# A change to a kernel

A Trainium2 kernel in raw Bass. Each change is traced through the code before it is run; then its result is given, and at the end why.

## The inputs

The reference program's inputs, by name, type and shape:

~~~text
x: float32 [16, 128, 256]
ctx_2048: float32 [16, 128, 256]
mask_BxS2_ff1: float32 [16, 128]
L0_attn_Wq: float32 [256, 256]
L0_attn_bq: float32 [256]
L0_attn_Bq: float32 [16, 256]
L0_attn_Aq: float32 [256, 16]
L0_attn_Wk: float32 [256, 256]
L0_attn_bk: float32 [256]
L0_attn_Bk: float32 [16, 256]
L0_attn_Ak: float32 [256, 16]
L0_attn_Wv: float32 [256, 256]
L0_attn_bv: float32 [256]
L0_attn_Bv: float32 [16, 256]
L0_attn_Av: float32 [256, 16]
L0_attn_Wo: float32 [256, 256]
L0_attn_bo: float32 [256]
L0_attn_Bo: float32 [16, 256]
L0_attn_Ao: float32 [256, 16]
L0_xattn_ssm_kernel: float32 [16, 256]
L0_xattn_D: float32 [16]
L0_ffn_W: float32 [256, 256]
L0_ffn_gate_w: float32 [8, 256]
L0_ffn_A: float32 [8, 16, 256]
L0_ffn_B: float32 [8, 256, 16]
L1_attn_W_K: float32 [16, 128, 256]
L1_attn_W_Q: float32 [16, 128, 256]
L1_attn_W_V: float32 [16, 128, 256]
L1_attn_W_O: float32 [256, 2048]
L1_xattn_Wq: float32 [256, 256]
L1_xattn_bq: float32 [256]
L1_xattn_Wk: float32 [256, 256]
L1_xattn_bk: float32 [256]
L1_xattn_Wv: float32 [256, 256]
L1_xattn_bv: float32 [256]
L1_xattn_Wqf: float32 [64, 16]
L1_xattn_Wkf: float32 [64, 16]
L1_xattn_Wo: float32 [256, 256]
L1_xattn_bo: float32 [256]
L1_ffn_sim_matrix: float32 [256, 32]
L1_ffn_gates: float32 [32]
L1_ffn_w_q: float32 [32, 64, 256]
L1_ffn_w_k: float32 [32, 64, 256]
L1_ffn_w_v: float32 [32, 64, 256]
L1_ffn_o_weights: float32 [32, 64, 256]
~~~

## The kernel

This version passes the check below. Parts that the changes do not touch are left out, as marked.

~~~python
from contextlib import ExitStack
import concourse.bass as bass
from concourse import mybir
F32 = mybir.dt.float32
F32R = mybir.dt.float32r
ALU = mybir.AluOpType
ACT = mybir.ActivationFunctionType
AX = mybir.AxisListType.X
P = 128
NB = 16
G = 4
NG = NB // G
D = 256
DC = D // P
GT = G * P
# ... lines 16 to 44 left out
class Norm:
    def __init__(self, pr, ctx):
        nc = pr.nc
        self.nc, self.pr = nc, pr
        sb = lambda n, shape, dt: ctx.enter_context(nc.sbuf_tensor(f"norm_{n}", shape, dt))
# ... lines 50 to 53 left out
        self.xT = (sb("xT_hi", [P, DC, GT], F32R), sb("xT_lo", [P, DC, GT], F32R))
# ... lines 55 to 63 left out
        self.base, self.split_base, self.banks = stage * NG, split_stages * NG, banks
# ... lines 65 to 71 left out
    def vector_stats(self, dve, it):
# ... lines 73 to 83 left out
        nc.vector.tensor_scalar(self.rstd[:], self.meanvar[:, :, 1], EPS, None, ALU.add).then_inc(self.s_var, 1)
# ... lines 85 to 108 left out
    def vector_lo(self, dve, it):
        for c in range(DC):
            dve.wait_ge(self.s_hi, DC * (self.done(it) - 1) + c + 1)
            self.nc.vector.tensor_tensor(self.xT[1][:, c, :], self.banks[c][:, :],
                                         self.xT[0][:, c, :].bitcast(F32), ALU.subtract).then_inc(self.s_lo, 1)
def stage_lora_attention(pr):
    nc, io, x, banks = pr.nc, pr.io, pr.x, pr.banks
    H, HD, R = 16, 16, 16
    RG = 4
# ... lines 118 to 121 left out
    with ExitStack() as ctx:
        sb = lambda n, shape, dt=F32: ctx.enter_context(nc.sbuf_tensor(f"la_{n}", shape, dt))
# ... lines 124 to 150 left out
        v_ps, v_ok = sem("v_in_psum"), sem("v_ready")
# ... lines 152 to 155 left out
        o_ps, x_ok = sem("out_in_psum"), sem("x_updated")
# ... lines 157 to 187 left out
        def _(pool):
# ... lines 189 to 194 left out
            def add_bias(it):
                pool.wait_ge(norm.s_xn, norm.done(it))
                nc.gpsimd.tensor_tensor(x[:, bass.ds(it * G, G), :], x[:, bass.ds(it * G, G), :],
                                        out_bias[:].unsqueeze(1).to_broadcast([P, G, D]), ALU.add).then_inc(xb_ok, 1)
# ... lines 199 to 208 left out
        def _(pe):
            xT = norm.xT
            def q_or_k(it, n, done):
                for m in range(DC):
                    if n == 0:
                        pe.wait_ge(norm.s_lo, DC * norm.split(it))
                        pe.wait_ge(v_ok, it * 2 + m + 1)
# ... lines 216 to 231 left out
            def scores(it, u):
                for s in range(4):
                    for d in range(2):
# ... lines 235 to 237 left out
                        rows = slice(32 * r, 32 * r + 32)
# ... lines 239 to 244 left out
            def turn(it, u):
                pe.wait_ge(exp_ok, RG + it * U + u + 1)
# ... lines 247 to 250 left out
            def weigh(it, u):
# ... lines 252 to 255 left out
                for s in range(4):
                    at = (j * H + head(r, s)) * P
# ... lines 258 to 261 left out
            def turn_o(it, j, last):
                pe.wait_ge(av_ok, BASE + it * G + j + 1)
                pe.wait_ge(ot_lo, ONE + it * G + j)
                if not last and j in (1, 2):
                    pe.wait_ge((v_ok, k_ok)[j - 1], (it + 1) * 2 + 1)
# ... lines 267 to 270 left out
            def project(it, j, last):
                pe.wait_ge(ot_lo, ONE + it * G + j + 1)
                pe.wait_ge(x_ok, ONE + it * G + j)
                if not last and j in (1, 2):
                    pe.wait_ge((v_ok, k_ok)[j - 1], (it + 1) * 2 + 2)
# ... lines 276 to 279 left out
            def group(it, last):
                for u in range(U + 3):
# ... lines 282 to 300 left out
                    if u == T_TURN:
                        pe.wait_ge(x_ok, ONE + it * G + 1)
# ... lines 303 to 305 left out
                    if u == T_Q:
                        pe.wait_ge(x_ok, ONE + it * G + 2)
# ... lines 308 to 339 left out
        def _(act):
# ... lines 341 to 350 left out
            def keep_v(it):
                for half in range(2):
                    act.wait_ge(v_ps, it * 2 + half + 1)
                    for jj in range(2):
                        for m in range(DC):
                            at = ((2 * half + jj) * H + 8 * m) * P
# ... lines 357 to 360 left out
                    last.then_inc(v_ok, 1)
            def exps(it, u):
# ... lines 363 to 366 left out
                if r == 0:
                    act.wait_ge(av_ok, BASE + it * G + u // RG - 1)
# ... lines 369 to 391 left out
            act.sem_inc(exp_ok, RG)
            for m, n in enumerate(ORDER):
                act.wait_ge(w_f32, m + 1)
                nc.scalar.copy(w[0][:, n], w_raw[:, n]).then_inc(w_hi, 1)
# ... lines 396 to 407 left out
        def _(dve):
# ... lines 409 to 415 left out
            def row_max(it, u, chain):
                n = it * U + u
                dve.wait_ge(s_ps, n + 1)
                dve.wait_ge(exp_ok, RG + n - 1)
# ... lines 420 to 429 left out
            def normalise(it, j, chain):
                dve.wait_ge(exp_ok, RG + it * U + (j + 1) * RG)
                chain.done(nc.vector.reciprocal(rsum[:, j % 2, :], sums[:, j % 2, :]))
                dve.wait_ge(av_ps, BASE + it * U + (j + 1) * RG)
# ... lines 434 to 438 left out
            def group(it, last):
                chain = Chain(dve, chain_s, it, U + G)
                chain.n = 2
                for u in range(U + 3):
# ... lines 443 to 458 left out
                    if j is not None:
# ... lines 460 to 462 left out
                        nc.vector.tensor_tensor(x[:, it * G + j, :], b_p[1][:, 0:D], x[:, it * G + j, :],
                                                ALU.add).then_inc(x_ok, 1)
                    if last:
                        if u == T_STATS:
                            dve.wait_ge(x_ok, ONE + G)
# ... lines 468 to 492 left out
            for m, n in enumerate(ORDER):
                dve.wait_ge(w_ps, m + 1)
                nc.vector.scalar_tensor_tensor(w_raw[:, n], b_s[n][:, :].rearrange("p (c o) -> p c o", c=DC),
                                               LORA, w_raw[:, n], ALU.mult, ALU.add).then_inc(w_f32, 1)
# ... lines 497 to 503 left out
            nc.vector.tensor_tensor(out_bias[:], b_t[:, 0:D], out_bias[:], ALU.add).then_inc(bias_ok, 1)
# ... lines 505 to 519 left out
def conv_products(pr, eng, i, distances=range(1, CONV_C)):
    own = conv_input(pr, i)
    for d in distances:
        last = eng.tensor_tensor(pr.kk[:, :, :, OFF[d]:OFF[d] + CONV_C - d], own[:, :, :, 0:CONV_C - d],
                                 own[:, :, :, d:CONV_C], ALU.mult)
    return last
def conv_squares(pr, eng, i):
    own = conv_input(pr, i)
# ... lines 528 to 532 left out
def stage_long_conv(pr):
    nc, io, x, banks = pr.nc, pr.io, pr.x, pr.banks
    H, C = CONV_H, CONV_C
# ... lines 536 to 542 left out
    with ExitStack() as ctx:
        sb = lambda n, shape, dt=F32: ctx.enter_context(nc.sbuf_tensor(f"lc_{n}", shape, dt))
# ... lines 545 to 547 left out
        xT = sb("xT", [P, DC, GT])
# ... lines 549 to 554 left out
        yq_ok, slot_ps, x_ok = sem("yq_ready"), sem("slot_turned"), sem("x_updated")
# ... lines 556 to 581 left out
        def _(pe):
# ... lines 583 to 610 left out
            def group(i, first, last):
                if not last:
                    conv(i + 1)
                if not first:
                    pe.wait_ge(x_ok, i * G)
# ... lines 616 to 625 left out
        def _(act):
# ... lines 627 to 647 left out
            nc.scalar.copy(pr.le_w[0], pr.le_w32[:]).then_inc(pr.le_hi, 1)
            nc.scalar.copy(pr.le_u[0][:], pr.le_u32[:]).then_inc(pr.le_hi, 1)
# ... lines 650 to 658 left out
        def _(dve):
            def add_sums(i):
                dve.wait_ge(slot_ps, (i + 1) * C)
                for j in range(G):
                    nc.vector.tensor_tensor(x[:, i * G + j, :], b_x[j // 2][:, (j % 2) * D:(j % 2) * D + D],
                                            x[:, i * G + j, :], ALU.add).then_inc(x_ok, 1)
            def group(i, first, last):
# ... lines 666 to 671 left out
                if last:
                    dve.wait_ge(x_ok, G)
# ... lines 674 to 693 left out
def stage_lora_experts(pr):
    nc, io, x, banks = pr.nc, pr.io, pr.x, pr.banks
    E, R, TOP, ALPHA = 8, 16, 2, 16.0
# ... lines 697 to 699 left out
    with ExitStack() as ctx:
        sb = lambda n, shape, dt=F32: ctx.enter_context(nc.sbuf_tensor(f"le_{n}", shape, dt))
# ... lines 702 to 713 left out
        hT = (sb("hT_hi", [P, 2, G * P], F32R), sb("hT_lo", [P, 2, G * P], F32R))
        RING = 4
        raw = [sb(f"raw{n}", [P, WIDE_CHUNK]) for n in range(RING)]
        p_ps, main_ok, h_ok = sem("proj_in_psum"), sem("main_added"), sem("h_kept")
        d_ok, e_ok, hw_ok = sem("logits_ready"), sem("exps_ready"), sem("hw_ready")
        h_ps, h_hi, h_lo = sem("hT_in_psum"), sem("hT_hi_ready"), sem("hT_ready")
        o_ps, x_ok = sem("out_in_psum"), sem("x_updated")
# ... lines 721 to 728 left out
        def _(sp):
            for n, (m, at) in enumerate(pieces):
                if n >= RING:
                    sp.wait_ge(wide_lo, n - RING + 1)
                sp.dma_start(raw[n % RING][:], io["wide_w"][m, :, at:at + WIDE_CHUNK]).then_inc(wide_in[n % RING], 16)
        @block.gpsimd
        def _(pool):
            def low_parts(first, last):
                for n in range(first, last):
                    m, at = pieces[n]
# ... lines 739 to 748 left out
        def _(pe):
# ... lines 750 to 761 left out
            def turn(it):
# ... lines 763 to 767 left out
                last.then_inc(h_ps, 1)
            turn(0)
            for it in range(NG):
# ... lines 771 to 775 left out
                for j in range(G):
                    pe.wait_ge(x_ok, it * G + j + 1)
# ... lines 778 to 780 left out
        def _(act):
            def high_parts(first, last):
                for n in range(first, last):
                    m, at = pieces[n]
                    act.wait_ge(wide_in[n % RING], 16 * (n // RING + 1))
                    nc.scalar.copy(pr.wide[m][0][:, at:at + WIDE_CHUNK], raw[n % RING][:]).then_inc(wide_hi, 1)
            for it in range(NG):
# ... lines 788 to 790 left out
                for j in range(G):
                    act.wait_ge(p_ps, it * G + j + 1)
                    nc.scalar.copy(h[:, it * G + j, :], b_o[j][:, D:D + E * R]).then_inc(h_ok, 1)
# ... lines 794 to 796 left out
            for it in range(NG):
                if it == T_TURN:
                    norm.scalar_hi(act, NG)
                act.wait_ge(h_ps, it + 1)
                if it >= 2:
                    act.wait_ge(o_ps, (it - 1) * G)
                nc.scalar.copy(hT[0][:, it % 2], b_h[it % 2][:, :]).then_inc(h_hi, 1)
# ... lines 804 to 806 left out
        def _(dve):
            def keep(it):
                for j in range(G):
                    dve.wait_ge(h_ok, it * G + j + 1)
                    nc.vector.tensor_tensor(x[:, it * G + j, :], b_o[j][:, 0:D], x[:, it * G + j, :], ALU.add)
                    nc.vector.tensor_copy(logit[:, bass.ds(it * G + j, 1), :],
                                          b_o[j][:, D + E * R:W].unsqueeze(1)).then_inc(main_ok, 1)
            dve.sem_inc(main_ok, G)
            dve.sem_inc(x_ok, G)
# ... lines 816 to 843 left out
            def weigh(it):
                nc.vector.tensor_tensor(
# ... lines 846 to 848 left out
                    .to_broadcast([P, G * E, R]), ALU.mult).then_inc(hw_ok, 1)
# ... lines 850 to 854 left out
            dve.wait_ge(h_ps, 1)
            weigh(1)
            low(0)
            for it in range(NG):
                if it + 2 < NG:
                    dve.wait_ge(h_ps, it + 2)
# ... lines 861 to 865 left out
                for j in range(G):
                    dve.wait_ge(o_ps, it * G + j + 1)
                    nc.vector.tensor_tensor(x[:, it * G + j, :], b_o[j][:, 0:D], x[:, it * G + j, :],
                                            ALU.add).then_inc(x_ok, 1)
                if it == 0:
                    dve.wait_ge(x_ok, G + G)
# ... lines 872 to 876 left out
def stage_wide_attention(pr):
    nc, io, x, banks = pr.nc, pr.io, pr.x, pr.banks
    H, HD = 16, 128
# ... lines 880 to 882 left out
    with ExitStack() as ctx:
        sb = lambda n, shape, dt=F32: ctx.enter_context(nc.sbuf_tensor(f"wa_{n}", shape, dt))
# ... lines 885 to 887 left out
        xT = norm.xT
        wq, wk, wv = [tuple(t[:].rearrange("p (c n) -> p c n", c=DC) for t in pr.wide[n]) for n in range(3)]
        wo = tuple(t[:].rearrange("p (h n) -> p h n", h=H) for t in pr.wide[3])
# ... lines 891 to 902 left out
        v_ps, v_ok = sem("v_in_psum"), sem("v_ready")
# ... lines 904 to 908 left out
        o_ps, x_ok = sem("out_in_psum"), sem("x_updated")
# ... lines 910 to 924 left out
        def _(pool):
            def normalise(n, s):
                pool.wait_ge(r_ok, BASE + n + 1)
                nc.gpsimd.tensor_tensor(prob[:, s], prob[:, s], rsum[:, s, :].unsqueeze(2).to_broadcast([P, G, P]),
                                        ALU.mult).then_inc(prob_ok, 1)
# ... lines 930 to 941 left out
        def _(pe):
# ... lines 943 to 950 left out
            def project_q(n, h, v_before):
                cols = slice(h * HD, (h + 1) * HD)
                pe.wait_ge(q_ok, BASE + n)
                pe.wait_ge(v_ok, BASE + v_before)
# ... lines 955 to 968 left out
            def values(n, unit, q_before):
                g, j = divmod(unit, G)
                pe.wait_ge(q_ok, BASE + q_before)
                pe.wait_ge(v_ok, BASE + n)
# ... lines 973 to 983 left out
            def weigh(it, h):
# ... lines 985 to 987 left out
                pe.wait_ge(v_ok, BASE + it * H + G * (g + 1))
# ... lines 989 to 993 left out
            def project(it, h):
                pe.wait_ge(z_lo, BASE + it * H + h + 1)
                if h == 0:
                    pe.wait_ge(x_ok, ONE + it * G)
# ... lines 998 to 1002 left out
            def group(it, last):
                n_v = G
                for t in range(H):
# ... lines 1006 to 1023 left out
                    if t == T_TURN:
                        pe.wait_ge(q_ok, BASE + it * H + H)
                        pe.wait_ge(v_ok, BASE + it * H + H)
# ... lines 1027 to 1052 left out
        def _(act):
# ... lines 1054 to 1060 left out
            def keep_q(n, s):
                act.wait_ge(q_ps, n + 1)
                act.wait_ge(s_ps, BASE + n - 1)
                nc.scalar.copy(q[:, s, :], b_p[0][:, :]).then_inc(q_ok, 1)
            def keep_v(it, unit):
# ... lines 1066 to 1069 left out
                nc.scalar.copy(v[:, g % 2, j, :], b_p[0][:, :]).then_inc(v_ok, 1)
            def group(it, last):
                for t in range(H):
# ... lines 1073 to 1086 left out
                    nc.scalar.copy(z[0][:, t % 2, :], b_z[:, :]).then_inc(z_hi, 1)
# ... lines 1088 to 1104 left out
        def _(dve):
            def row_max(n, s, chain):
                dve.wait_ge(s_ps, BASE + n + 1)
                dve.wait_ge(t_ps, BASE + n - 1)
                nc.vector.tensor_tensor(prob[:, s], b_s[s][:, :].rearrange("p (j k) -> p j k", j=G),
                                        causal[:].unsqueeze(1).to_broadcast([P, G, P]), ALU.add)\
# ... lines 1111 to 1113 left out
                nc.vector.tensor_scalar(negmax[:, s, :], negmax[:, s, :], -SCALE, None, ALU.mult)\
# ... lines 1115 to 1123 left out
            def group(it, last):
                chain = Chain(dve, chain_s, it, H)
                chain.n = 1
                for t in range(H):
# ... lines 1128 to 1138 left out
                    if t == T_STATS:
                        if last:
                            dve.wait_ge(x_ok, ONE + G)
# ... lines 1142 to 1152 left out
                for j in range(G):
                    nc.vector.tensor_tensor(x[:, it * G + j, :], b_o[j // 2][:, (j % 2) * D:(j % 2) * D + D],
                                            x[:, it * G + j, :], ALU.add).then_inc(x_ok, 1)
# ... lines 1156 to 1160 left out
            dve.sem_inc(x_ok, ONE)
# ... lines 1162 to 1170 left out
def first_layer_and_wide_attention(pr):
    nc = pr.nc
    W = D + P + 8
    with ExitStack() as ctx:
        sb = lambda c, n, shape, dt=F32: c.enter_context(nc.sbuf_tensor(n, shape, dt))
        pr.le_w_or_z = (sb(ctx, "le_w_or_z_hi", [P, 2 * GT], F32R), sb(ctx, "le_w_or_z_lo", [P, 2 * GT], F32R))
        pr.le_w = [t[:, 0:DC * W].rearrange("p (c n) -> p c n", c=DC) for t in pr.le_w_or_z]
        pr.le_u = (sb(ctx, "le_u_hi", [P, D], F32R), sb(ctx, "le_u_lo", [P, D], F32R))
        pr.le_order = sb(ctx, "le_order", [P, 8])
# ... lines 1180 to 1192 left out
        pr.wide = [tuple(sb(ctx, f"wide{n}_{part}", [P, WIDE_COLS], F32R) for part in ("hi", "lo"))
# ... lines 1194 to 1197 left out
def linear_attention(pr, ctx, mix):
    nc, io, x, banks = pr.nc, pr.io, pr.x, pr.banks
    H, HD, F = 16, 16, 64
# ... lines 1201 to 1208 left out
    sb = lambda n, shape, dt=F32: ctx.enter_context(nc.sbuf_tensor(f"li_{n}", shape, dt))
    both = lambda n, shape: (sb(f"{n}_hi", shape, F32R), sb(f"{n}_lo", shape, F32R))
# ... lines 1211 to 1216 left out
    vo32 = sb("vo32", [P, 2, DC, D])
    vo = both("vo", [P, 2, DC, D])
    v_bias = sb("v_bias", [P, D])
    k_bias = sb("k_bias", [P, HF])
    out_bias = sb("out_bias", [P, D])
    mqk = both("mqk", [P, 2, DC, HF])
    q_bias = sb("q_bias", [P, T])
# ... lines 1224 to 1231 stand in the diff
    rden = sb("rden", [P, 2, H])
    o = sb("o", [P, 2, D])
    oT = both("oT", [P, 2, DC, P])
# ... lines 1235 to 1240 left out
    v_ps, v_ok = sem("v_in_psum"), sem("v_ready")
# ... lines 1242 to 1244 left out
    o_ps, xb_ok, x_ok = sem("out_in_psum"), sem("x_biased"), sem("x_updated")
# ... lines 1246 to 1253 left out
    def sync_program(sp):
        sp.dma_start(bqk[:], io["li_bqk"]).then_inc(loaded, 16)
        sp.dma_start(kt32[:, :, 0:G], io["ctx_rev"][:, :, 0:G]).then_inc(late_loaded, 16)
        sp.wait_ge(late_loaded, 16 * NLATE)
        sp.dma_start(kt32[:, :, G:NB], io["ctx_rev"][:, :, G:NB]).then_inc(kt_loaded, 16)
        mix.sync_loads(sp)
        sp.dma_start(mix.w[:], io["em_w"]).then_inc(mix.w_loaded, 16)
    def gpsimd_program(pool):
# ... lines 1262 to 1264 left out
        def add_bias(it):
            pool.wait_ge(norm.s_xn, norm.done(it))
            nc.gpsimd.tensor_tensor(x[:, bass.ds(it * G, G), :], x[:, bass.ds(it * G, G), :],
                                    out_bias[:].unsqueeze(1).to_broadcast([P, G, D]), ALU.add).then_inc(xb_ok, 1)
        add_bias(0)
        mix.gpsimd_setup(pool)
# ... lines 1271 to 1275 left out
    def tensor_program(pe):
        def keys(n, s):
            pe.wait_ge(kt_lo, n + 1)
            for half in range(2):
                cols = slice(half * HC, (half + 1) * HC)
                pe.wait_ge(k_sum, BASE + 2 * n + half - 1)
                for c in range(DC):
                    last = product(nc, b_k[half][:, :], pair(kt, slice(None), s, c),
                                   pair(mqk, slice(None), 1, c, cols), c == 0, c == DC - 1)
                last.then_inc(k_ps, 1)
            pe.wait_ge(v_ok, ONE + n)
            for c in range(DC):
                last = product(nc, b_v[:, 0:D], pair(kt, slice(None), s, c), pair(vo, slice(None), 0, c),
                               c == 0, c == DC - 1)
            last.then_inc(v_ps, 1)
        def key_values(n, s):
            pe.wait_ge(k_ok, 2 * n + 2)
            pe.wait_ge(v_ok, ONE + n + 1)
# ... lines 1294 to 1298 left out
        def queries(it, p, heads):
            pe.wait_ge(norm.s_lo, DC * norm.split(it))
            for t in heads:
                pe.wait_ge(q_ok, BASE + it * 2 * T + p * T + t - 1)
                tokens = slice(2 * P * p, 2 * P * (p + 1))
                for c in range(DC):
                    last = product(nc, b_p[t % 2][:, 0:2 * P],
                                   pair(mqk, slice(None), 0, c, slice(t * P, (t + 1) * P)),
                                   pair(norm.xT, slice(None), c, tokens), c == 0, c == DC - 1)
                last.then_inc(q_ps, 1)
        def numerators(it, j):
# ... lines 1310 to 1313 left out
            for t in range(T):
                last = nc.tensor.matmul(b_qkv[:, t * 2 * VW:(t + 1) * 2 * VW], qp[:, t, j * P:(j + 1) * P],
# ... lines 1316 to 1323 left out
        def project(n, s):
            pe.wait_ge(ot_lo, ONE + n + 1)
            pe.wait_ge(x_ok, ONE + n)
            for c in range(DC):
                last = product(nc, b_o, pair(oT, slice(None), s, c), pair(vo, slice(None), 1, c),
                               c == 0, c == DC - 1)
            last.then_inc(o_ps, 1)
        def group(it, last):
            for j in range(G):
# ... lines 1333 to 1337 left out
                if j == T_TURN + 1 and last:
                    pe.wait_ge(mix.kept, DC)
# ... lines 1340 to 1352 left out
        for n, (what, c, half) in enumerate(FOLDS):
# ... lines 1354 to 1358 left out
            if what == "k_row":
                nc.tensor.matmul(banks[n][:, :], bqk[:, 1, half:half + 1].to_broadcast([P, P]), wf[:, 1, :],
# ... lines 1361 to 1382 left out
        pe.wait_ge(v_ok, ONE + NB)
        pe.wait_ge(x_ok, ONE + NB)
    def scalar_program(act):
# ... lines 1386 to 1391 left out
        def keep_kv(n, s):
# ... lines 1393 to 1396 left out
            nc.scalar.copy(kv[F:2 * F, s, :, VW:2 * VW], src[F:2 * F, :, VW:2 * VW]).then_inc(kv_ok, 1)
# ... lines 1398 to 1403 left out
        def group(it, last):
            for j in range(G):
# ... lines 1406 to 1408 left out
                if j >= T_TURN and last:
                    mix.scalar_keep(act, NG + j - T_TURN, j - T_TURN)
# ... lines 1411 to 1416 left out
                nc.scalar.copy(oT[0][:, j % 2, :, :], b_ot.rearrange("p (c t) -> p c t", c=DC))\
# ... lines 1418 to 1422 left out
        for n, (what, c, half) in enumerate(FOLDS):
            act.wait_ge(fold_ps, n + 1)
            cols = slice(half * HC, (half + 1) * HC)
            if what != "k_row":
                w = 0 if what == "q" else 1
                nc.scalar.copy(mqk[0][:, w, c, cols], banks[n % 8][:, :]).then_inc(fold_hi, 1)
            if n == NK:
                act.wait_ge(late_loaded, 16 * NLATE)
                nc.scalar.copy(vo[0][:], vo32[:]).then_inc(w_hi, 1)
                keep_kt(0, 0)
        keep_kt(1, 1)
        mix.scalar_setup(act)
        act.wait_ge(fold_lo, len(FOLDS) + 1)
        act.wait_ge(clear, 2)
        for t in range(T):
            act.wait_ge(q_ps, t + 1)
            nc.scalar.activation(qp[:, t, 0:2 * P], b_p[t % 2][:, 0:2 * P], ACT.Relu,
# ... lines 1440 to 1445 left out
    def vector_program(dve):
        def kt_rest(n, s):
            dve.wait_ge(kt_hi, n + 1)
            nc.vector.tensor_tensor(kt[1][:, s], kt32[:, :, bass.ds(n, 1), :].rearrange("p c b t -> p c (b t)"),
                                    kt[0][:, s].bitcast(F32), ALU.subtract).then_inc(kt_lo, 1)
        def keep_keys(n, s):
            dve.wait_ge(kv_ps, BASE + n - 1)
            halves = [(half, kp[:, s, half * HC:(half + 1) * HC]) for half in range(2)]
            for half, out in halves:
                dve.wait_ge(k_ps, 2 * n + half + 1)
                nc.vector.tensor_tensor(out, b_k[half][:, :], k_bias[:, half * HC:(half + 1) * HC], ALU.add)\
                    .then_inc(k_sum, 1)
            dve.wait_ge(v_ps, n + 1)
            nc.vector.tensor_tensor(va[:, s, :, 0:HD], b_v[:, 0:D].rearrange("p (h d) -> p h d", h=H),
                                    v_bias[:].rearrange("p (h d) -> p h d", h=H), ALU.add).then_inc(v_ok, 1)
            for half, out in halves:
                dve.wait_ge(k_sum, BASE + 2 * n + half + 1)
                nc.vector.tensor_scalar(out, out, 0.0, mask[:, bass.ds(n, 1)], ALU.max, ALU.mult)\
                    .then_inc(k_ok, 1)
        def group(it, last):
            chain = Chain(dve, chain_s, it, 2 * G)
            for j in range(G):
# ... lines 1468 to 1476 left out
                chain.done(nc.vector.tensor_scalar(rden[:, s, :], src[:, :, HD], 1e-8, None, ALU.add))
                chain.done(nc.vector.reciprocal(rden[:, s, :], rden[:, s, :]))
                dve.wait_ge(ot_ps, BASE + n - 1)
                nc.vector.tensor_tensor(o[:, s, :].rearrange("p (h d) -> p h d", h=H), src[:, :, 0:HD],
                                        rden[:, s, :].unsqueeze(2).to_broadcast([P, H, HD]), ALU.mult)\
                    .then_inc(n_ok, 1)
                if j == T_STATS:
                    if last:
                        dve.wait_ge(x_ok, ONE + G)
# ... lines 1486 to 1497 left out
                nc.vector.tensor_tensor(x[:, n, :], b_o, x[:, n, :], ALU.add).then_inc(x_ok, 1)
                if j in (T_APPLY, T_TURN) and last:
                    dve.wait_ge(x_ok, ONE + (j + 1) * G)
                    norm.vector_stats(dve, NG + j)
                if last:
                    dve.wait_ge(x_ok, ONE + n + 1)
                    mix.vector_tail_stats(j)
                if last and j == T_TURN:
                    mix.vector_tail_var(dve, 0, 3, 1)
                if last and j == T_TURN + 1:
                    mix.vector_tail_var(dve, 3, 4, 2)
                    mix.vector_tail_apply(dve, 0, 3, 1)
                    mix.vector_tail_apply(dve, 3, 4, 2)
            chain.close()
        dve.sem_inc(k_sum, BASE)
        for event in (v_ok, n_ok, ot_lo, x_ok):
            dve.sem_inc(event, ONE)
        for n, (what, c, half) in enumerate(FOLDS):
            cols = slice(half * HC, (half + 1) * HC)
# ... lines 1517 to 1524 left out
            if n == NK:
                dve.wait_ge(w_hi, 1)
                nc.vector.tensor_tensor(vo[1][:], vo32[:], vo[0][:].bitcast(F32), ALU.subtract).then_inc(w_lo, 1)
# ... lines 1528 to 1533 left out
        mix.vector_setup(dve)
        with dve.Fori(0, NG - 1) as it:
            group(it, False)
        group(NG - 1, True)
    return sync_program, gpsimd_program, tensor_program, scalar_program, vector_program
# ... lines 1539 to 1551 stand in the diff
        self.xT = sb("xT", [P, DC, NB, P])
        self.rep = sb("rep", [P, DC, NB])
        self.rep2 = sb("rep2", [P, DC, NB])
        self.stats = sb("stats", [P, G, 6])
# ... lines 1556 to 1564 left out
        self.row_group = sb("row_group", [P, RG])
# ... lines 1566 to 1569 left out
        self.weight = sb("weight", [NB, E])
        self.act_mask = sb("act_mask", [NB, E])
        self.best = sb("best", [NB, 2, 8])
        self.left = sb("left", [NB, 2, E])
        self.small = sb("small", [NB, 4])
        self.route = sb("route", [NB, RG, E])
        self.routeT = sb("routeT", [P, RG, NB])
        self.loaded, self.w_loaded, self.const_ok = sem("loaded"), sem("w_loaded"), sem("consts")
        self.kept = sem("input_kept")
        self.s_stats, self.s_aggr, self.s_var = sem("tail_stats"), sem("tail_aggr"), sem("tail_var_ready")
        self.s_rstd, self.s_xn, self.s_tr = sem("tail_rstd_ready"), sem("tail_xn_ready"), sem("tail_xT_in_psum")
        self.rep_tail, self.rep_ok = sem("rep_of_the_tail"), sem("rep_ready")
        self.rn_in, self.rn_ok = sem("norms_in"), sem("rnorms_ready")
        self.simn_ok, self.simT_ps, self.sim_ok = sem("sim_of_length_one"), sem("sim_in_psum"), sem("sim_ready")
        self.sig_in, self.aff_ps = sem("gate_exps"), sem("affinity_in_psum")
        self.exp_in, self.exp_ok = sem("exp_in"), sem("exp_ready")
        self.r_ok, self.rT_ps, self.rT_ok = sem("routing_ready"), sem("routingT_in_psum"), sem("routingT_ready")
        self.v_ps, self.o_ps = sem("mix_v_in_psum"), sem("mix_o_in_psum")
        self.v_ok = [sem("mix_v_kept_act"), sem("mix_v_kept_vec")]
        self.o_ok = [sem("mix_o_kept_act"), sem("mix_o_kept_vec")]
# ... lines 1590 to 1601 stand in the diff
        sp.dma_start(self.gates[:], io["em_gates"]).then_inc(self.loaded, 16)
# ... lines 1603 to 1614 stand in the diff
        self.nc.gpsimd.tensor_tensor(self.sim_len[:], self.sim_len[:], self.pr.minus_half[0:self.E, 0:1], ALU.pow)\
            .then_inc(self.rn_ok, 1)
    def gpsimd_finish(self, pool):
        half = self.pr.minus_half
# ... lines 1619 to 1626 left out
    def vector_setup(self, dve):
# ... lines 1628 to 1630 left out
        chain.done(nc.vector.tensor_tensor(self.simT2[:], self.simT[:], self.simT[:], ALU.mult))
        nc.vector.tensor_reduce(self.sim_len[:], self.simT2[:], AX, ALU.add).then_inc(self.rn_in, 1)
        dve.wait_ge(self.sig_in, 1)
        chain.done(nc.vector.tensor_scalar(self.sig[:], self.sig[:], 1.0, None, ALU.add))
# ... lines 1635 to 1637 left out
        nc.vector.tensor_scalar(self.simT[:], self.simT[:], self.sim_len[:, 0:1], None, ALU.mult)\
# ... lines 1639 to 1641 left out
    def vector_tail_var(self, dve, first, last, n):
# ... lines 1643 to 1647 left out
        self.nc.vector.tensor_scalar(self.rstd[:, first:last], self.meanvar[:, first:last, 1], EPS, None, ALU.add)\
            .then_inc(self.s_var, 1)
    def vector_tail_apply(self, dve, first, last, n):
        dve.wait_ge(self.s_rstd, n)
        for j in range(first, last):
            ins = self.nc.vector.tensor_scalar(self.xn[:, j, :], self.pr.x[:, NB - G + j, :],
                                               self.meanvar[:, j, 0:1], self.rstd[:, j:j + 1],
                                               ALU.subtract, ALU.mult)
        ins.then_inc(self.s_xn, 1)
# ... lines 1657 to 1672 stand in the diff
            last = nc.tensor.transpose(banks[6][:, c * E:(c + 1) * E], self.simT[:, c * P:(c + 1) * P],
                                       ident[0:E, 0:E])
        last.then_inc(self.simT_ps, 1)
        pe.wait_ge(self.kept, 2 * DC)
# ... lines 1677 to 1703 left out
        for n in range(4):
            c, half = divmod(n, 2)
            for m in range(8):
                at = (8 * half + m) * D + c * P
                last = nc.tensor.matmul(banks[n][:, m * 64:(m + 1) * 64], self.w[:, 0, at:at + P],
# ... lines 1709 to 1743 stand in the diff
        self.nc.scalar.activation(self.sig[:], self.gates[:], ACT.Exp, scale=-1.0).then_inc(self.sig_in, 1)
    def scalar_keep(self, act, it, g):
        norm = self.pr.norm
        for c in range(DC):
            act.wait_ge(norm.s_tr, DC * (norm.done(it) - 1) + c + 1)
            for j in range(G):
                last = self.nc.scalar.activation(self.xT[:, c, g * G + j, :], norm.banks[c][:, j * P:(j + 1) * P],
                                                 ACT.Identity, accum_out=self.rep[:, c, g * G + j:g * G + j + 1])
            last.then_inc(self.kept, 1)
    def scalar_program(self, act):
        nc, banks = self.nc, self.pr.banks
        act.wait_ge(self.simT_ps, 1)
        nc.scalar.copy(self.sim[:], banks[6][:, 0:DC * self.E].rearrange("p (c e) -> p c e", c=DC))\
# ... lines 1757 to 1760 left out
        nc.scalar.copy(self.xT[:, :, NB - G:NB - 1, :], early.rearrange("p c (b t) -> p c b t", b=3))\
            .then_inc(self.kept, 1)
        act.wait_ge(self.rep_tail, 2)
        nc.scalar.copy(self.xT[:, :, NB - 1, :], late).then_inc(self.kept, 1)
        act.wait_ge(self.exp_in, 1)
# ... lines 1766 to 1780 stand in the diff
        chain = Chain(dve, self.chain_s, 0, 12)
        dve.wait_ge(self.s_tr, 1)
        nc.vector.tensor_reduce(self.rep[:, :, NB - G:NB - 1], early.rearrange("p c (b t) -> p c b t", b=3), AX,
                                ALU.add).then_inc(self.rep_tail, 1)
        dve.wait_ge(self.s_tr, 2)
        nc.vector.tensor_reduce(self.rep[:, :, NB - 1], late, AX, ALU.add).then_inc(self.rep_tail, 1)
        dve.wait_ge(self.kept, 3 * DC)
        dve.wait_ge(self.rep_tail, 2)
        nc.vector.tensor_tensor(self.rep2[:], self.rep[:], self.rep[:], ALU.mult).then_inc(self.rep_ok, 1)
# ... lines 1790 to 1793 left out
        chain.done(nc.vector.scalar_tensor_tensor(logit[:], banks[4][0:NB, 0:E], self.repn[:, 0:1], self.sig[:],
                                                  ALU.mult, ALU.subtract))
        chain.done(nc.vector.max(best[:, 0, :], logit[:]))
        nc.vector.tensor_scalar(gated[:], logit[:], 0.0, None, ALU.max)
        nc.vector.tensor_scalar(small[:, 0:1], best[:, 0, 0:1], 0.0, -1.0, ALU.max, ALU.mult).then_inc(self.exp_in, 1)
# ... lines 1799 to 1803 left out
        chain.done(nc.vector.tensor_scalar(left[:, 0, :], left[:, 1, :], self.LOW / 2, small[:, 1:2],
                                           ALU.is_lt, ALU.mult))
        chain.done(nc.vector.tensor_tensor(mask[:], mask[:], left[:, 0, :], ALU.max))
        dve.wait_ge(self.exp_ok, 1)
        chain.done(nc.vector.tensor_tensor(weight[:], weight[:], mask[:], ALU.mult))
        chain.done(nc.vector.tensor_reduce(small[:, 2:3], weight[:], AX, ALU.add))
        chain.done(nc.vector.reciprocal(small[:, 3:4], small[:, 2:3]))
        chain.done(nc.vector.tensor_scalar(weight[:], weight[:], small[:, 3:4], None, ALU.mult))
        chain.done(nc.vector.tensor_tensor(self.route[:], weight[:].unsqueeze(1).to_broadcast([NB, RG, E]),
                                           mask[:].unsqueeze(1).to_broadcast([NB, RG, E]), ALU.mult))
        chain.close()
# ... lines 1815 to 1839 stand in the diff
        mix = ExpertMix(pr, ctx)
        li_sync, li_gpsimd, li_tensor, li_scalar, li_vector = linear_attention(pr, ctx, mix)
        block = ctx.enter_context(nc.Block())
        @block.sync
        def _(sp):
            li_sync(sp)
            mix.sync_stores(sp)
        @block.gpsimd
        def _(pool):
            li_gpsimd(pool)
            mix.gpsimd_finish(pool)
        @block.tensor
        def _(pe):
            li_tensor(pe)
            mix.tensor_program(pe)
        @block.scalar
        def _(act):
            li_scalar(act)
            mix.scalar_program(act)
        @block.vector
        def _(dve):
            li_vector(dve)
            mix.vector_program(dve)
def store_output(pr):
    nc, io = pr.nc, pr.io
    stored = pr.sem("stored")
    with nc.Block() as block:
        @block.sync
        def _(sp):
            sp.dma_start(io["out"].rearrange("b t d -> t b d"), pr.x[:]).then_inc(stored, 16)
            sp.wait_ge(stored, 16)
def build(nc, io, stages):
    pr = Program(nc, io)
    with ExitStack() as ctx:
        pr.x = ctx.enter_context(nc.sbuf_tensor("x", [P, NB, D], F32))
        pr.ident = ctx.enter_context(nc.sbuf_tensor("ident", [P, P], F32))
        pr.wait_slot = ctx.enter_context(nc.sbuf_tensor("wait_slot", [1, 1], F32))
        pr.minus_half = ctx.enter_context(nc.sbuf_tensor("minus_half", [P, G], F32))
        pr.psum = ctx.enter_context(nc.psum_tensor("bank", [P, 8, 512], F32))
        pr.banks = [pr.psum[:, n, :] for n in range(8)]
        pr.norm = Norm(pr, ctx)
        pr.h_or_fold = ctx.enter_context(nc.sbuf_tensor("h_or_fold", [P, 2 * DC * D + 2 * 512], F32))
        pr.x_loaded = [pr.sem(f"x_loaded{t}") for t in range(NG)]
        pr.const_ok = pr.sem("consts_ready")
        pr.conv_loaded = nc.alloc_semaphore(name="conv_consts_loaded")
        pr.le_loaded = nc.alloc_semaphore(name="le_weights_loaded")
        pr.le_hi = nc.alloc_semaphore(name="le_weights_hi")
        pr.fold_loaded = nc.alloc_semaphore(name="li_fold_loaded")
# ... lines 1888 to 1894 left out
def kernel(**inputs):
# ... lines 1896 to 1899 left out
    def chunks(w):
        return w.reshape(DC, P, -1).transpose(1, 0, 2)
# ... lines 1902 to 1910 left out
    r["l0_qk_bias"] = np.stack([a["L0_attn_bq"].reshape(DC, P).T, a["L0_attn_bk"].reshape(DC, P).T], axis=1)
    r["l0_v_bias"] = a["L0_attn_bv"].reshape(DC, P).T
    r["l0_o_bias"] = np.broadcast_to(a["L0_attn_bo"], (P, D))
    r["ctx_rev"] = a["ctx_2048"].transpose(2, 0, 1).reshape(DC, P, NB, P)[:, ::-1].transpose(1, 0, 2, 3)
# ... lines 1915 to 1918 left out
    r["le_w"] = np.concatenate([chunks(a["L0_ffn_W"].T), chunks(a["L0_ffn_A"].reshape(P, D).T),
                                chunks(a["L0_ffn_gate_w"].T)], axis=2)
    r["le_u"] = a["L0_ffn_B"].transpose(0, 2, 1).reshape(P, D)
    r["le_order"] = np.broadcast_to(np.arange(8, 0, -1, dtype=np.float32), (P, 8))
    wide = [chunks(a[f"L1_attn_W_{n}"].reshape(-1, D).T).reshape(P, -1) for n in "QKV"]
    wide.append(a["L1_attn_W_O"].T.reshape(16, P, D).transpose(1, 0, 2).reshape(P, -1))
    r["wide_w"] = np.stack(wide)
    r["causal"] = np.triu(np.full((P, P), -1e30, np.float32), 1)
    reverse = lambda t: t.reshape(DC, P, -1)[:, ::-1].transpose(1, 0, 2)
    wk = a["L1_xattn_Wk"].reshape(D, DC, P)[:, :, ::-1].reshape(D, D)
# ... lines 1929 to 1933 left out
    r["li_fold"] = np.concatenate([wqk.reshape(P, -1), wf.reshape(P, -1)], axis=1)
    r["li_bqk"] = np.stack([a[f"L1_xattn_b{n}"].reshape(DC, P).T for n in "qk"], axis=1)
    r["li_vo"] = np.stack([reverse(a["L1_xattn_Wv"].T), chunks(a["L1_xattn_Wo"].T)], axis=1)
    r["li_v_bias"] = np.broadcast_to(a["L1_xattn_bv"], (P, D))
# ... lines 1938 to 1944 stand in the diff
    r["em_gates"] = np.broadcast_to(a["L1_ffn_gates"], (NB, 32))
    nc = bacc.Bacc("TRN2", target_bir_lowering=False, num_devices=1)
    arrays, io = {}, {}
# ... lines 1948 to 1953 left out
    got = run_bass_kernel_spmd(nc, [arrays], core_ids=[0])
    return got.results[0]["out_x"]
~~~

## The check

Each version is built for the chip and then run in the instruction-level simulator with its race detector on. The run must end, and the outputs must be finite and agree with the reference within bounds. A version can fail by a data race, a semaphore race, a deadlock, NaN or inf, wrong values, a read of memory that it has not written, or a refusal by the build. The simulator fills memory that was never written with NaN and refuses most reads of bytes that still belong to an earlier tile.

## Change 1, to the kernel above

~~~diff
--- before.py
+++ after.py
@@ -1224,8 +1224,8 @@
     mask = sb("mask", [P, NB])
     kt32 = sb("kt32", [P, DC, NB, P])
     kt = both("kt", [P, 2, DC, P])
-    mix.share(kt32, vo32)
     qp = sb("qp", [P, T, GT])
+    mix.share(kt32, qp)
     kp = sb("kp", [P, 2, HF])
     va = sb("va", [P, 2, H, VW])
     kv = sb("kv", [P, 2, T, 2 * VW])
@@ -1539,13 +1539,11 @@
 class ExpertMix:
     E, H, K = 32, 64, 16
     RG = P // E
-    NP = NB // 2
-    HQ, DQ = H // RG, D // RG
     LOW = -3e38
     def __init__(self, pr, ctx):
         nc = pr.nc
         self.nc, self.pr = nc, pr
-        E, H, RG, NP = self.E, self.H, self.RG, self.NP
+        E, H, RG = self.E, self.H, self.RG
         sb = lambda n, shape, dt=F32: ctx.enter_context(nc.sbuf_tensor(f"em_{n}", shape, dt))
         sem = lambda n: pr.sem(f"em_{n}")
         self.w = sb("w", [P, 2, 4096])
@@ -1590,12 +1588,12 @@
         self.h_ps, self.h_ok = sem("hT_in_psum"), [sem("hT_kept_act"), sem("hT_kept_vec")]
         self.out_ps, self.x_ok, self.stored = sem("out_in_psum"), sem("x_updated"), sem("stored")
         self.chain_s, self.setup_s = sem("vector_chain"), sem("setup_chain")
-    def share(self, kt32, vo32):
-        both = kt32[:].rearrange("p c b t -> p (c b t)")
-        half = DC * NB * self.H
-        self.wvT = both[:, 0:half].rearrange("p (c b h) -> p c b h", c=DC, b=NB)
-        self.wo = both[:, half:2 * half].rearrange("p (b d) -> p b d", b=self.NP)
-        self.hT = vo32[:].rearrange("p w c d -> p (w c d)").rearrange("p (b t) -> p b t", b=self.NP)
+    def share(self, kt32, qp):
+        self.wvT = kt32[:].rearrange("p c b t -> p (c b t)").rearrange("p (c b r h) -> p c b r h", c=DC, b=NB, r=2)
+        flat = qp[:].rearrange("p t n -> p (t n)")
+        half = NB * P
+        self.wo = flat[:, 0:half].rearrange("p (b d) -> p b d", b=NB)
+        self.hT = flat[:, half:2 * half].rearrange("p (b t) -> p b t", b=NB)
     def sync_loads(self, sp):
         io = self.pr.io
         sp.dma_start(self.simT[:], io["em_simT"]).then_inc(self.loaded, 16)
@@ -1603,12 +1601,11 @@
         sp.dma_start(self.row_group[:], io["em_row_group"]).then_inc(self.loaded, 16)
     def sync_stores(self, sp):
         x, out = self.pr.x, self.pr.io["out"]
-        for m in range(self.NP // 2):
-            for par in range(2):
-                sp.wait_ge(self.x_ok, 2 * m + par + 1)
-                sp.dma_start(out[4 * m + par:4 * m + 4:2].rearrange("b t d -> t b d"),
-                             x[:, 4 * m + par:4 * m + 4:2, :]).then_inc(self.stored, 16)
-        sp.wait_ge(self.stored, 16 * self.NP)
+        for g in range(NG):
+            sp.wait_ge(self.x_ok, 2 * g + 2)
+            for b in range(G * g, G * g + G, 2):
+                sp.dma_start(out[b:b + 2].rearrange("b t d -> t b d"), x[:, b:b + 2, :]).then_inc(self.stored, 16)
+        sp.wait_ge(self.stored, 16 * NB // 2)
     def gpsimd_setup(self, pool):
         self.nc.gpsimd.memset(self.ones[:], 1.0).then_inc(self.const_ok, 1)
         pool.wait_ge(self.rn_in, 1)
@@ -1657,16 +1654,20 @@
     def tail_banks(self):
         psum = self.pr.psum
         return psum[:, 2:4, 0:3 * P], psum[:, 5, 0:DC * P].rearrange("p (c t) -> p c t", c=DC)
-    def v_bank(self, n):
+    def v_banks(self, n):
         c, half = divmod(n, 2)
-        out = self.wvT[:, c].rearrange("p b (g h) -> p h g b", g=self.RG)[:, 8 * half:8 * half + 8]
-        return out, self.pr.banks[n].rearrange("p (h g b) -> p h g b", h=8, g=self.RG)
+        own = self.pr.banks[n].rearrange("p (h g b) -> p h g b", h=8, g=self.RG)
+        for r in range(2):
+            out = self.wvT[:, c, :, r].rearrange("p b (g h) -> p h g b", g=self.RG)[:, 8 * half:8 * half + 8]
+            yield out, own
     def o_bank(self, n):
-        out = self.wo.rearrange("p b (q i) -> p i q b", q=self.RG)[:, 16 * n:16 * n + 16]
-        return out, self.pr.banks[4 + n].rearrange("p (i q b) -> p i q b", i=16, q=self.RG)
+        out = self.wo.rearrange("p b (q i) -> p i q b", q=self.RG)[:, 8 * n:8 * n + 8]
+        return out, self.pr.banks[4 + n].rearrange("p (i q b) -> p i q b", i=8, q=self.RG)
+    def h_bank(self, n):
+        return self.hT[:, G * n:G * n + G, :], self.pr.banks[n].rearrange("p (b t) -> p b t", b=G)
     def tensor_program(self, pe):
         nc, pr, banks = self.nc, self.pr, self.pr.banks
-        E, H, NP = self.E, self.H, self.NP
+        E, H = self.E, self.H
         ident, norm, xT, rep = pr.ident, pr.norm, self.xT, self.rep
         pe.wait_ge(self.simn_ok, 1)
         for c in range(DC):
@@ -1709,35 +1710,34 @@
                                         self.routeT[:].rearrange("p g b -> p (g b)"), start=True, stop=True)
             last.then_inc(self.v_ps, 1)
         for n in range(4):
-            for m in range(16):
-                at = (16 * n + m) * H
-                for par in range(2):
-                    last = nc.tensor.matmul(banks[4 + n][H * par:H * par + H, m * 32:(m + 1) * 32],
-                                            self.w[:, 1, at:at + H], self.routeT[:, :, NP * par:NP * par + NP],
-                                            start=True, stop=True)
+            for m in range(8):
+                at = (8 * n + m) * P
+                last = nc.tensor.matmul(banks[4 + n][:, m * 64:(m + 1) * 64], self.w[:, 1, at:at + P],
+                                        self.routeT[:].rearrange("p g b -> p (g b)"), start=True, stop=True)
             last.then_inc(self.o_ps, 1)
         for part in self.v_ok:
             pe.wait_ge(part, 2)
-        for p in range(NP):
+        for b in range(NB):
             for c in range(DC):
-                for par in range(2):
-                    last = nc.tensor.matmul(banks[2 + p // 4][H * par:H * par + H, p % 4 * P:p % 4 * P + P],
-                                            self.wvT[:, c, NP * par + p, :], xT[:, c, 2 * p + par, :],
-                                            start=(c == 0), stop=(c == DC - 1))
-            if p % 4 == 3:
+                last = nc.tensor.matmul(banks[b // G][:, b % G * P:b % G * P + P],
+                                        self.wvT[:, c, b].rearrange("p r h -> p (r h)"), xT[:, c, b, :],
+                                        start=(c == 0), stop=(c == DC - 1))
+            if b % G == G - 1:
                 last.then_inc(self.h_ps, 1)
         for part in self.o_ok:
             pe.wait_ge(part, 2)
-        for p in range(NP):
-            if p % 4 == 0:
-                pe.wait_ge(self.h_ok[p // 4], 1)
-            if p == 6:
-                pe.wait_ge(self.h_ok[0], 1)
-            for par in range(2):
-                rows = slice(H * par, H * par + H)
-                last = nc.tensor.matmul(banks[(4, 6, 0, 2)[p // 2] + par][:, p % 2 * D:p % 2 * D + D],
-                                        self.hT[rows, p, :], self.wo[rows, p, :], start=True, stop=True)
-                if p % 2:
+        for b in range(NB):
+            g = b // G
+            if b % G == 0:
+                pe.wait_ge(self.h_ok[g % 2], g // 2 + 1)
+            if b == 2 * G:
+                for part in self.h_ok:
+                    pe.wait_ge(part, 1)
+            for half in range(2):
+                rows = slice(H * half, H * half + H)
+                last = nc.tensor.matmul(banks[(4, 6, 0, 2)[g] + half][:, b % G * P:b % G * P + P],
+                                        self.hT[rows, b, :], self.wo[rows, b, :], start=True, stop=True)
+                if b % G == G - 1:
                     last.then_inc(self.out_ps, 1)
     def scalar_setup(self, act):
         act.wait_ge(self.loaded, 16 * 3)
@@ -1766,15 +1766,18 @@
         nc.scalar.activation(self.weight[:], self.gated[:], ACT.Exp, bias=self.small[:, 0:1]).then_inc(self.exp_ok, 1)
         for n in (0, 2):
             act.wait_ge(self.v_ps, n + 1)
-            nc.scalar.copy(*self.v_bank(n)).then_inc(self.v_ok[0], 1)
+            for out, own in self.v_banks(n):
+                last = nc.scalar.copy(out, own)
+            last.then_inc(self.v_ok[0], 1)
         for n in (0, 2):
             act.wait_ge(self.o_ps, n + 1)
             nc.scalar.copy(*self.o_bank(n)).then_inc(self.o_ok[0], 1)
-        act.wait_ge(self.h_ps, 1)
-        nc.scalar.copy(self.hT[:, 0:4, :], banks[2].rearrange("p (b t) -> p b t", b=4)).then_inc(self.h_ok[0], 1)
+        for n in (0, 2):
+            act.wait_ge(self.h_ps, n + 1)
+            nc.scalar.copy(*self.h_bank(n)).then_inc(self.h_ok[0], 1)
     def vector_program(self, dve):
         nc, x, banks = self.nc, self.pr.x, self.pr.banks
-        E, H, K, RG, NP = self.E, self.H, self.K, self.RG, self.NP
+        E, RG = self.E, self.RG
         logit, gated, mask, weight = self.logit, self.gated, self.act_mask, self.weight
         best, left, small = self.best, self.left, self.small
         early, late = self.tail_banks()
@@ -1815,25 +1818,26 @@
         dve.sem_inc(self.r_ok, 1)
         dve.wait_ge(self.rT_ps, 1)
         nc.vector.tensor_tensor(
-            self.routeT[:].rearrange("p g (r b) -> p g r b", r=2),
-            banks[7][:, 0:NB].rearrange("p (b r) -> p r b", r=2).unsqueeze(1).to_broadcast([P, RG, 2, NP]),
-            self.row_group[:].unsqueeze(2).unsqueeze(3).to_broadcast([P, RG, 2, NP]), ALU.mult)\
+            self.routeT[:], banks[7][:, 0:NB].unsqueeze(1).to_broadcast([P, RG, NB]),
+            self.row_group[:].unsqueeze(2).to_broadcast([P, RG, NB]), ALU.mult)\
             .then_inc(self.rT_ok, 1)
         for n in (1, 3):
             dve.wait_ge(self.v_ps, n + 1)
-            nc.vector.tensor_copy(*self.v_bank(n)).then_inc(self.v_ok[1], 1)
+            for out, own in self.v_banks(n):
+                last = nc.vector.tensor_copy(out, own)
+            last.then_inc(self.v_ok[1], 1)
         for n in (1, 3):
             dve.wait_ge(self.o_ps, n + 1)
             nc.vector.tensor_copy(*self.o_bank(n)).then_inc(self.o_ok[1], 1)
-        dve.wait_ge(self.h_ps, 2)
-        nc.vector.tensor_copy(self.hT[:, 4:8, :], banks[3].rearrange("p (b t) -> p b t", b=4))\
-            .then_inc(self.h_ok[1], 1)
-        for m in range(NP // 2):
-            for par in range(2):
-                dve.wait_ge(self.out_ps, 2 * m + par + 1)
-                bank = banks[(4, 6, 0, 2)[m] + par].rearrange("p (b d) -> p b d", b=2)
-                own = x[:, 4 * m + par:4 * m + 4:2, :]
-                nc.vector.tensor_tensor(own, bank, own, ALU.add).then_inc(self.x_ok, 1)
+        for n in (1, 3):
+            dve.wait_ge(self.h_ps, n + 1)
+            nc.vector.tensor_copy(*self.h_bank(n)).then_inc(self.h_ok[1], 1)
+        for g in range(NG):
+            for half in range(2):
+                dve.wait_ge(self.out_ps, 2 * g + half + 1)
+                own = x[:, G * g:G * g + G, P * half:P * half + P]
+                nc.vector.tensor_tensor(own, banks[(4, 6, 0, 2)[g] + half].rearrange("p (b d) -> p b d", b=G), own,
+                                        ALU.add).then_inc(self.x_ok, 1)
 def stage_linear_attention_and_expert_mix(pr):
     nc = pr.nc
     with ExitStack() as ctx:
@@ -1938,7 +1942,7 @@
     r["li_o_bias"] = np.broadcast_to(a["L1_xattn_bo"], (P, D))
     r["li_mask"] = a["mask_BxS2_ff1"].T
     by_quarter = lambda w: w.reshape(32, 4, -1).transpose(1, 0, 2).reshape(P, -1)
-    wo = a["L1_ffn_o_weights"].reshape(32, 64, 4, 64).transpose(2, 0, 3, 1).reshape(P, -1)
+    wo = a["L1_ffn_o_weights"].reshape(32, 64, 2, 4, 32).transpose(3, 0, 4, 2, 1).reshape(P, -1)
     r["em_w"] = np.stack([by_quarter(a["L1_ffn_w_v"]), wo], axis=1)
     r["em_row_group"] = np.repeat(np.eye(4, dtype=np.float32), 32, axis=0)
     r["em_simT"] = a["L1_ffn_sim_matrix"].T
~~~

### Trace

1. Hunks in order.
- `share(kt32, qp)` now follows the allocation of `qp`. The old call took `vo32`.
- `NP`, `HQ` and `DQ` leave the class.
- `wvT` becomes `(c b r h)` over all of `kt32`; `wo` and `hT` become views of `qp`.
- `sync_stores`: per `g`, one wait on `x_ok` and two DMAs.
- `v_banks` yields two copies; `o_bank` uses i=8; `h_bank` is new.
- PE: O matmuls write 128 partitions, H uses banks 0-3, and the last product splits D in halves over banks 4,5 / 6,7 / 0,1 / 2,3.
- ACT and DVE: doubled v copies, two h copies each, `routeT` in natural b order, final adds by (g, half).
- Host: `wo` is permuted by `(3,0,4,2,1)`.

2. Shapes of the views. `kt32` is DC*NB*P = 2*16*128 = 4096 words per partition; `wvT` is 2*16*2*64 = 4096. `qp` is [P, T, 512]. `HF` is 1024 (H*F = 16*64, and `HC` halves fill a bank of 512), and `kv` packs two heads per `t`, so T = 8 and `qp` holds 4096 words. `wo` takes 0:2048 and `hT` 2048:4096. Neither runs past the end or overlaps the other. No tensor is added, so there is no space question.

3. Does `wo` or `hT` overwrite `qp` while it is still needed? `qp` is written by ACT's Relu and read by PE in `numerators`: `nc.tensor.matmul(b_qkv..., qp[:, t, j * P:(j + 1) * P]`. The first new write is ACT's `o_bank(0)` after `act.wait_ge(self.o_ps, 1)`. That increment sits on a PE matmul issued after all of `li_tensor`. The Trainium skill's TensorE page says matmuls complete in program order, so every `numerators` read is over. The DVE writes wait on `o_ps` and `h_ps` alike. ACT's Relu writes precede those reads, so they are ordered too. Some writers of `qp` may stand in the left-out lines; the printed ones close.

4. Does `wvT` over the second half of `kt32` collide? That half used to hold `wo`, written after `o_ps`; now it is written after `v_ps`. Readers of `kt32` are ACT `keep_kt` and DVE `kt_rest`. PE waits `kt_lo` n+1 in `keys`, and `kt_rest` waits `kt_hi`, so by any `v_ps` increment both have finished for n = 15.

5. V product. Row (g,e) of `w[:, 0]` holds h = 16g+hh. Bank n column m*64+g*16+b is hh = 8*half+m. `own` is [P,8,4,16]. `out` is `wvT[:, c, :, r]` as p b (g h), turned and cut to [P,8,4,16] with steps 1, 16 and 128. Three free dims remain, as on the PSUM side. For n=0: c=0, hh 0..7; n=3: c=1, hh 8..15. Both r copies are filled, so nothing of `wvT` stays unwritten.

6. Only the second copy carries `v_ok`. Can PE see the first unfinished? Both run on one engine; the Trainium skill's PSUM page calls the ScalarE and VectorE queues strict FIFO. Its DVE page warns of a dependent read on the same engine with no semaphore, but the two copies do not read each other's output. PE waits on the later one's completion, the same form as the x `ins.then_inc` in `vector_tail_apply`. The second copy writes disjoint bytes. No early release is visible.

7. `routeT`: out [P,4,16], bank 7 columns broadcast over g, `row_group` broadcast over b. One PSUM input and one SBUF input. Column b is now batch b for both products. The old parity order is gone, and with it its users `NP * par + p` and `routeT[:, :, NP*par:...]`.

8. O product. The host tensor has axes e, h, half, q, i; the transpose gives (q,e), i, half, h. For i = 8n+m, `at = i*128` and the 128 columns are (half,h). The last is at = 31*128, ending at 4096. Output partition 64*half+h, column m*64+q*16+b. `o_bank(n)` writes `wo[:, b, q*32+i]` for i in 8n..8n+7; d = 128*half+32q+i, matching the reshape. All 128 words per b are filled by four banks.

9. H product. Is a bank overwritten before its v copy is read? PE waits both `v_ok` at 2: ACT read banks 0 and 2, DVE banks 1 and 3. Then b=0 goes to bank 0, columns 0:128, c=0 start, c=1 accumulate; b=1 starts only after b=0 is complete, so clearing the bank's bits harms nothing. b=7 ends bank 1, b=15 bank 3. `h_ps` reaches 4. The stationary operand is (r h), hence rows 0-63 and 64-127 of the result both hold h. `xT[:, c, b, :]` is covered by the earlier `kept` wait and the tail copies; the left-out lines hold the later waits, unchanged.

10. Last product. `o_ok` at 2 each means banks 4-7 have been read.
- b=0: `h_ok[0] >= 1`; bank 4 from rows 0-63, bank 5 from rows 64-127.
- b=4: `h_ok[1] >= 1`; banks 6, 7.
- b=8: `h_ok[0] >= 2`, then both >= 1; banks 0 and 1 were read by h copies 0 and 1, and hT 8..11 is ready. Covered.
- b=12: `h_ok[1] >= 2`; bank 2 was read by ACT's second copy (seen at b=8), bank 3 by DVE's second.

Different row tiles into one bank at the same time are forbidden by the Trainium skill's PSUM page; is that met? half 0 always goes to the even bank, half 1 to the odd, so each bank sees one row tile in this phase. Lower-half `hT` meets lower-half `wo`, giving d 0..127; upper gives 128..255. Stationary and moving operands start on the same partition, 0 or 64.

11. Output. At b%4==3, half 0 raises `out_ps` to 2g+1 and half 1 to 2g+2. DVE waits 2g+half+1: g=0 reads bank 4 at 1 and bank 5 at 2; g=3 reads bank 2 at 7 and bank 3 at 8. PE may still be writing bank 5 while bank 4 is read; that is a different bank, and the bank 4 writes have completed in order. `own` is [P,4,128], as is the bank view. PE passed `x_ok >= ONE + NB` of linear attention beforehand, so x is settled.

12. Stores. g waits `x_ok` 2g+2, both halves; DMAs of b, b+1. Total 8 DMAs, 128; `16 * NB // 2` = 128. Later DVE adds touch other batches.

13. Deadlock? ACT order is v0,v2,o0,o2,h0,h2; DVE v1,v3,o1,o3,h1,h3, then outs. PE issues V, O, H with only `v_ok` between, then needs `o_ok` and `h_ok`. Every wait has an earlier source. ACT's `h_ps >= 3` needs no `h_ok`.

14. Dropped names: `NP`, `K` and `H` in `vector_program`. Printed lines use none; the left-out lines 1790-1803 and 1677-1703 cannot be read, and nothing is guessed.

15. Weighing: index maps, banks and counts all agree. The riskiest new access is `wo` over `qp`, closed by `act.wait_ge(self.o_ps, n + 1)` behind PE's ordered matmuls; next is the reuse of banks 0-3, closed by the `h_ok` waits. The forecast is a pass.

Verdict before the run: it passes the check (chance of passing: 90 in 100).

### Result

The version passed the check. It also gave the right result on a Trainium2 chip.

## Why change 1 passed

A near version was refused by the build:

~~~text
AssertionError: matmul: the stationary operand (lhsT) lowers to [[4096, 128], [0, 2], [1, 64]], which must be a [K, M] pattern with exactly one free dimension (got 3 dims including the partition dim); slice or rearrange lhsT so its free dims merge (the compiler back end: "RHS AP can only have one free dimension")
  line 1889, in build: stage(pr)
  line 1851, in stage_linear_attention_and_expert_mix: @block.tensor
  line 1854, in _: mix.tensor_program(pe)
  line 1722, in tensor_program: last = nc.tensor.matmul(banks[b // G][:, b % G * P:b % G * P + P],
~~~

From that version to this one (the hunks that bear on the fault; 4 others are left out):

~~~diff
--- before.py
+++ after.py
@@ -1225,6 +1225,6 @@
     kt32 = sb("kt32", [P, DC, NB, P])
     kt = both("kt", [P, 2, DC, P])
-    mix.share(kt32)
     qp = sb("qp", [P, T, GT])
+    mix.share(kt32, qp)
     kp = sb("kp", [P, 2, HF])
     va = sb("va", [P, 2, H, VW])
@@ -1592,9 +1589,10 @@
         self.out_ps, self.x_ok, self.stored = sem("out_in_psum"), sem("x_updated"), sem("stored")
         self.chain_s, self.setup_s = sem("vector_chain"), sem("setup_chain")
-    def share(self, kt32):
-        both = kt32[:].rearrange("p c b t -> p (c b t)")
-        half = DC * NB * self.H
-        self.wvT = both[:, 0:half].rearrange("p (c b h) -> p c b h", c=DC, b=NB)
-        self.wo = both[:, half:2 * half].rearrange("p (b d) -> p b d", b=NB)
+    def share(self, kt32, qp):
+        self.wvT = kt32[:].rearrange("p c b t -> p (c b t)").rearrange("p (c b r h) -> p c b r h", c=DC, b=NB, r=2)
+        flat = qp[:].rearrange("p t n -> p (t n)")
+        half = NB * P
+        self.wo = flat[:, 0:half].rearrange("p (b d) -> p b d", b=NB)
+        self.hT = flat[:, half:2 * half].rearrange("p (b t) -> p b t", b=NB)
     def sync_loads(self, sp):
         io = self.pr.io
@@ -1657,8 +1655,10 @@
         psum = self.pr.psum
         return psum[:, 2:4, 0:3 * P], psum[:, 5, 0:DC * P].rearrange("p (c t) -> p c t", c=DC)
-    def v_bank(self, n):
+    def v_banks(self, n):
         c, half = divmod(n, 2)
-        out = self.wvT[:, c].rearrange("p b (g h) -> p h g b", g=self.RG)[:, 8 * half:8 * half + 8]
-        return out, self.pr.banks[n].rearrange("p (h g b) -> p h g b", h=8, g=self.RG)
+        own = self.pr.banks[n].rearrange("p (h g b) -> p h g b", h=8, g=self.RG)
+        for r in range(2):
+            out = self.wvT[:, c, :, r].rearrange("p b (g h) -> p h g b", g=self.RG)[:, 8 * half:8 * half + 8]
+            yield out, own
     def o_bank(self, n):
         out = self.wo.rearrange("p b (q i) -> p i q b", q=self.RG)[:, 8 * n:8 * n + 8]
@@ -1721,5 +1721,5 @@
             for c in range(DC):
                 last = nc.tensor.matmul(banks[b // G][:, b % G * P:b % G * P + P],
-                                        self.wvT[:, c, b, :].unsqueeze(1).to_broadcast([P, 2, H]), xT[:, c, b, :],
+                                        self.wvT[:, c, b].rearrange("p r h -> p (r h)"), xT[:, c, b, :],
                                         start=(c == 0), stop=(c == DC - 1))
             if b % G == G - 1:
@@ -1767,5 +1767,7 @@
         for n in (0, 2):
             act.wait_ge(self.v_ps, n + 1)
-            nc.scalar.copy(*self.v_bank(n)).then_inc(self.v_ok[0], 1)
+            for out, own in self.v_banks(n):
+                last = nc.scalar.copy(out, own)
+            last.then_inc(self.v_ok[0], 1)
         for n in (0, 2):
             act.wait_ge(self.o_ps, n + 1)
@@ -1822,5 +1824,7 @@
         for n in (1, 3):
             dve.wait_ge(self.v_ps, n + 1)
-            nc.vector.tensor_copy(*self.v_bank(n)).then_inc(self.v_ok[1], 1)
+            for out, own in self.v_banks(n):
+                last = nc.vector.tensor_copy(out, own)
+            last.then_inc(self.v_ok[1], 1)
         for n in (1, 3):
             dve.wait_ge(self.o_ps, n + 1)
~~~

The easiest place to break was the stationary operand of the H product. That product needs the 64 rows of H twice, on partitions 0-63 and 64-127, so that the last product can run on two row halves.

The near version doubled them inside the matmul with `self.wvT[:, c, b, :].unsqueeze(1).to_broadcast([P, 2, H])`. The build refused its pattern `[[4096, 128], [0, 2], [1, 64]]`: a step of 0 cannot merge with the unit step, and the message allows exactly one free dimension. That rule comes from the message.

This version stores both copies. `v_banks` writes r = 0 and r = 1, and `self.wvT[:, c, b].rearrange("p r h -> p (r h)")` has steps 64 and 1 with counts 2 and 64, which merge into one run of 128.

The second copy makes `wvT` 2*16*2*64 = 4096 words, all of `kt32`, so `wo` moves to `qp`, beside `hT`. `act.wait_ge(self.o_ps, n + 1)` and its DVE twin protect that reuse: the increment is on a PE matmul issued after the last `numerators`, and the Trainium skill's TensorE page has matmuls complete in program order. The simulator run and the chip result agree; neither isolates one ordering.

The trace in hindsight. The forecast was right. One detail is false: step 14 counts lines 1790-1803 as left out, but lines 1794 to 1798 of that range are printed, and they use none of the dropped names. Steps 3, 9 and 10 carried it: `qp` is free once `o_ps` arrives, and `h_ok` guards banks 0-3 before the last product. Recounted: 8 stores give 128, equal to `16 * NB // 2`; `h_ps` reaches 4 and `out_ps` 8. The gap is in step 9, which names the stationary operand as (r h) but never tests whether its free dimensions merge, the one rule the near version broke. Step 2 inferred T and HF, whose definitions are left out. Steps 3, 9 and 14 lean on left-out lines. The result settles that the build accepts all operands and that no needed name was dropped.

To carry over. When a matmul's stationary operand is to be duplicated or reshaped, write out its step and count pairs and check that the free dimensions merge into one; a broadcast step of 0 before a unit step does not. If the copy is stored instead, recheck who last read the memory that it and the displaced buffers now take.
